# A change to a kernel

A Trainium2 kernel in Tile for eight cores. Each change is traced through the code before it is run; then its result is given, and at the end why.

## The inputs

From the reference program:

~~~python
kernel_name = 'mk_adaln_d1_jaxref_r2_d6423a'
~~~

The reference program's inputs, by name, type and shape, before any split over the cores:

~~~text
L0_attn_x: bfloat16 [2, 4096, 512]
L0_attn_wq: bfloat16 [512, 512]
L0_attn_wk: bfloat16 [512, 512]
L0_attn_wv: bfloat16 [512, 512]
L0_attn_wo: bfloat16 [512, 512]
L0_attn_wg1: bfloat16 [512, 128]
L0_attn_wg2: bfloat16 [128, 512]
L0_attn_norm_w: bfloat16 [512]
L0_ffn_W_r: bfloat16 [512, 512]
L0_ffn_W_k: bfloat16 [512, 512]
L0_ffn_W_v: bfloat16 [512, 512]
L0_ffn_mu_r: bfloat16 [512]
L0_ffn_mu_k: bfloat16 [512]
L0_c: bfloat16 [2, 512]
L0_wmod: bfloat16 [512, 3072]
~~~

## The kernel

This version passes the check below. Lines that stand in the diff are not repeated here, as marked.

~~~python
import numpy as np
import concourse.bass as bass
from concourse import mybir
from concourse.libnrt import (
    PhysicalAddress,
    get_dma_mask_from_physical,
    physical_to_logical_core_id,
)
A = mybir.AluOpType
AF = mybir.ActivationFunctionType
BF = mybir.dt.bfloat16
F32 = mybir.dt.float32
U8 = mybir.dt.uint8
G8 = [list(range(8))]
PSUM = bass.MemoryType.PSUM
POOL = mybir.EngineType.Pool
SP = mybir.EngineType.SP
P = 128
E = 512
NP = 4
EPS = 1e-5
def input_shard_spec():
    return {
        "L0_attn_x": ("core_a", ("core_b", "hbm"), None),
        "L0_c": ("core_a", None),
    }
def _chip(arm):
    base = (int(arm) % 128) // 8 * 8
    return {physical_to_logical_core_id(base + k, arm.node_id_4) % 8: base + k for k in range(8)}
def _const_table():
    s = np.arange(128)[:, None]
    t = np.arange(32)[None, :]
    sm = s % 32
    ident = np.eye(128)
    m4 = (sm // 4 < t // 4)
# ... lines 36 to 42 stand in the diff
        b, j = divmod(pid, 4)
        for i in range(3):
            if i < j:
                tab[pid, 4 * b + i] = 1.0
            else:
                tab[pid, 8 + i] = 1.0
        if j > 0:
            tab[pid, 16 + pid - 1] = 1.0
    return np.tile(tab.reshape(1, 8 * 24), (128, 1))
def kernel(tc, ins, outs):
    nc = tc.nc
    out = outs[0]
    V, S, G, T = nc.vector, nc.scalar, nc.gpsimd, nc.tensor
    from contextlib import ExitStack
    with ExitStack() as es:
        cst = es.enter_context(tc.tile_pool(name="cst", bufs=1))
# ... lines 59 to 102 stand in the diff
            nc.sync.dma_start_transpose(out=t[:], in_=ins[nme][:, :])
# ... lines 104 to 173 stand in the diff
        for h in range(4):
            f = f2[:, h % 2, :]
# ... lines 176 to 184 stand in the diff
            off = 0
            n = 512
            while n >= 8:
                sv = src.rearrange("p (n two l) -> p n two l", two=2, l=2)
                dst = D[:, off : off + n] if n > 8 else D128[:, h, :]
                G.tensor_tensor(out=dst.rearrange("p (n l) -> p n l", l=2), in0=sv[:, :, 0, :], in1=sv[:, :, 1, :], op=A.mult)
# ... lines 191 to 226 stand in the diff
                    o, n = doffs[b]
                    d = Dbf[:, h, o : o + n]
                dv = d.rearrange("p (n two l) -> p n two l", two=2, l=2)
                nb = 256 // b
                q = QB[:, h, :].rearrange("p (n two i l) -> p n two i l", two=2, i=b, l=2)
                k = KB[:, h, :].rearrange("p (n two i l) -> p n two i l", two=2, i=b, l=2)
                dl = dv[:, :, 0, :].unsqueeze(2).to_broadcast([P, nb, b, 2])
# ... lines 234 to 312 stand in the diff
                    cp, cl = c % 4, c // 4
                    for i in (0, 2):
# ... lines 315 to 357 stand in the diff
            inc = cc.remote_dma_broadcast_einops(
# ... lines 359 to 382 stand in the diff
            V.tensor_scalar(out=sgn[:], in0=p[:], scalar1=0.0, scalar2=0.5, op0=A.is_ge, op1=A.subtract)
# ... lines 384 to 398 stand in the diff
            sf = s_[:].rearrange("p h v -> p (h v)")
            V.tensor_scalar(out=sf, in0=every[:, i].rearrange("p h v -> p (h v)"), scalar1=cm[:, i : i + 1], scalar2=None, op0=A.mult)
            V.scalar_tensor_tensor(out=sf, in0=every[:, 4 + i].rearrange("p h v -> p (h v)"), scalar=cm[:, 4 + i : 5 + i], in1=sf,
                                   op0=A.mult, op1=A.add)
            sel.append(s_)
        cur = sel[0][:, :, 0:P]
        for i in range(1, 3):
            dd = sb([P, 4], F32, tag="dd", bufs=2)
            V.tensor_scalar(out=dd[:], in0=sel[i][:, :, P], scalar1=cm[:, 8 + i : 9 + i], scalar2=None, op0=A.add)
            nxt = sb([P, 4, P], tag="sin", bufs=2)
            for h in range(4):
                V.scalar_tensor_tensor(out=nxt[:, h, :], in0=cur[:, h, :], scalar=dd[:, h : h + 1], in1=sel[i][:, h, 0:P],
# ... lines 411 to 462 stand in the diff
        with tc.collective(replica_groups=G8, shared_outs=[ev2[:]], sems=1) as cc:
# ... lines 464 to 538 stand in the diff
~~~

## The check

Each version is built for the chip and then run in the instruction-level simulator with its race detector on. The run must end, and the outputs must be finite and agree with the reference within bounds. A version can fail by a data race, a semaphore race, a deadlock, NaN or inf, wrong values, a read of memory that it has not written, or a refusal by the build. The simulator fills memory that was never written with NaN and refuses most reads of bytes that still belong to an earlier tile. Tile gives a tile its slot at its first write; tiles of one tag take their slots in the order in which the code first writes them, while other ready work may be reordered; a deadlock over slots is found when the kernel is built. The race detector takes semaphore waits and drains, with what follows from them, as order. Queue order serves between TensorE's matmuls and transposes, except in the row-tile case below; on another engine it does not order a compute instruction's write after an earlier compute instruction's read, whatever the distance. It also counts as data races, when nothing orders them, two engines on one PSUM bank and 32-partition quadrant, reads included; two matmuls from different row tiles of one tiling mode into one bank and quadrant; and two Pool instructions in which different Q7 cores both read or both write the same 16 partitions, the cores being counted from each operand's start partition. A wait on an engine's compute instruction covers its earlier compute instructions. Most reads of SBUF or PSUM bytes last written under another tensor's name are refused, padding included.

## Change 1, to the kernel above

~~~diff
--- before.py
+++ after.py
@@ -36,7 +36,9 @@
     m2 = (sm // 4 == t // 4) & (sm // 2 < t // 2)
     m1 = (sm // 2 == t // 2) & (sm < t)
     m0 = sm == t
-    return np.concatenate([ident, m4, m2, m1, m0], axis=1).astype(np.float32)
+    m8 = (sm // 8 < t // 8)
+    m4 = (sm // 8 == t // 8) & m4
+    return np.concatenate([ident, m4, m2, m1, m0, m8], axis=1).astype(np.float32)
 def _core_table():
     tab = np.zeros((8, 24), np.float32)
     for pid in range(8):
@@ -59,44 +61,47 @@
         wk_ = es.enter_context(tc.tile_pool(name="wk", bufs=1))
         mm = es.enter_context(tc.tile_pool(name="mm", bufs=1, space=PSUM))
         dr = es.enter_context(tc.tile_pool(name="dr", bufs=1, space=bass.MemoryType.DRAM))
-        def ps(shape, dt=F32, tag="mm", bufs=4):
-            return mm.tile(shape, dt, tag=tag, bufs=bufs, name=tag)
+        PB = {"mm": 3, "lv": 3, "tp": 2}
+        def ps(shape, dt=F32, tag="mm"):
+            return mm.tile(shape, dt, tag=tag, bufs=PB[tag], name=tag)
         def sb(shape, dt=BF, tag=None, bufs=1):
             return wk_.tile(shape, dt, tag=tag, bufs=bufs, name=tag)
+        def cols(ap, i):
+            return ap.rearrange("p k (cp t cl) -> p k cp t cl", cp=4, cl=2)[:, :, i // 2, :, i % 2]
+        x = sb([P, 8, E], tag="x")
+        xv = ins["L0_attn_x"][0, :, :].rearrange("(cl cp p) e -> cp p cl e", cl=2, cp=4)
+        for cp in range(4):
+            (nc.sync if cp % 2 == 0 else nc.scalar).dma_start(out=x[:, 2 * cp : 2 * cp + 2, :], in_=xv[cp])
         cT = cst.tile([P, 4], BF, name="cT")
-        nc.scalar.dma_start(out=cT[:], in_=ins["L0_c"][:, :].rearrange("o (k p) -> p (o k)", p=P))
+        nc.gpsimd.dma_start(out=cT[:], in_=ins["L0_c"][:, :].rearrange("o (k p) -> p (o k)", p=P))
         tab = nc.inline_tensor(_const_table(), name="ctab")
-        ctf = cst.tile([P, 256], F32, name="ctf")
+        ctf = cst.tile([P, 288], F32, name="ctf")
         nc.gpsimd.dma_start(out=ctf[:], in_=tab[:, :])
-        x = sb([P, 8, E], tag="x")
-        xv = ins["L0_attn_x"][0, :, :].rearrange("(cl cp th tl) e -> cp th tl cl e", cl=2, cp=4, th=2)
-        for i in range(8):
-            nc.sync.dma_start(out=x[:, i, :], in_=xv[i // 2, i % 2])
         wmv = ins["L0_wmod"][:, :].rearrange("(k p) n -> p k n", p=P)
         def load_w(name, shape_k, n, eng):
             t = cst.tile([P, shape_k, n], BF, name=name + "_s")
             eng.dma_start(out=t[:], in_=ins[name][:, :].rearrange("(k p) n -> p k n", p=P))
             return t
         def load_mod(m, eng):
-            t = sb([P, 4, E], tag="wmod", bufs=3)
-            eng.dma_start(out=t[:], in_=wmv[:, :, m * E : (m + 1) * E])
+            t = sb([P, 4, 2 * E], tag="wmod", bufs=2)
+            eng.dma_start(out=t[:], in_=wmv[:, :, m * E : (m + 2) * E])
             return t
-        mod_sa = load_mod(0, nc.scalar)
-        mod_ca = load_mod(1, nc.scalar)
+        mod01 = load_mod(0, nc.scalar)
         wkk = load_w("L0_attn_wk", 4, E, nc.sync)
         wq = load_w("L0_attn_wq", 4, E, nc.sync)
         wv = load_w("L0_attn_wv", 4, E, nc.sync)
-        wg1 = load_w("L0_attn_wg1", 4, P, nc.scalar)
-        wg2 = cst.tile([P, E], BF, name="wg2")
-        nc.scalar.dma_start(out=wg2[:], in_=ins["L0_attn_wg2"][:, :])
         vec = cst.tile([P, 3, 4], BF, name="vec")
         for j, nme in enumerate(("L0_attn_norm_w", "L0_ffn_mu_r", "L0_ffn_mu_k")):
-            nc.scalar.dma_start(out=vec[:, j, :], in_=ins[nme].rearrange("(k p) -> p k", p=P))
+            nc.gpsimd.dma_start(out=vec[:, j, :], in_=ins[nme].rearrange("(k p) -> p k", p=P))
         ctb = nc.inline_tensor(_core_table(), name="cotab")
         pid = nc.gpsimd.partition_id()
         cm = cst.tile([P, 24], F32, name="cm")
         nc.gpsimd.dma_start(out=cm[:], in_=ctb[:, bass.ds(pid * 24, 24)])
+        wg1 = load_w("L0_attn_wg1", 4, P, nc.sync)
+        wg2 = cst.tile([P, E], BF, name="wg2")
+        nc.sync.dma_start(out=wg2[:], in_=ins["L0_attn_wg2"][:, :])
         wo = load_w("L0_attn_wo", 4, E, nc.sync)
+        mod23 = load_mod(2, nc.sync)
         ffnT = {}
         for nme in ("L0_ffn_W_r", "L0_ffn_W_k", "L0_ffn_W_v"):
             t = cst.tile([P, 4, E], BF, name=nme + "_T")
@@ -104,70 +109,94 @@
             ffnT[nme] = t
         idb = cst.tile([P, P], BF, name="idb")
         V.tensor_copy(out=idb[:], in_=ctf[:, 0:128])
-        msk = cst.tile([P, 4, 8, 32], U8, name="msk")
-        for r in range(1, 4):
-            V.tensor_copy(
-                out=msk[:, r], in_=ctf[:, 128 + 32 * r : 160 + 32 * r].unsqueeze(1).to_broadcast([P, 8, 32])
-            )
-        mulm = cst.tile([P, 16, 32], F32, name="mulm")
-        V.tensor_copy(out=mulm[:], in_=ctf[:, 128:160].unsqueeze(1).to_broadcast([P, 16, 32]))
-        vecf = cst.tile([P, 3, 4], F32, name="vecf")
-        V.tensor_copy(out=vecf[:], in_=vec[:])
+        mhalf = cst.tile([P, 1], F32, name="mhalf")
+        V.memset(mhalf[:], -0.5)
+        onesE = cst.tile([P, P], BF, name="onesE")
+        G.memset(onesE[:], -1.0 / E)
+        m32 = cst.tile([P, 4, 8, 32], U8, name="m32")
+        m8 = cst.tile([P, 8, 32], U8, name="m8")
+        diagm = cst.tile([P, 8, 32], F32, name="diagm")
         sg = cst.tile([P, 4], BF, name="sg")
         S.activation(out=sg[:], in_=cT[:], func=AF.Sigmoid)
         sc = cst.tile([P, 4], BF, name="sc")
         V.tensor_tensor(out=sc[:], in0=cT[:], in1=sg[:], op=A.mult)
-        scb = cst.tile([P, 4, P], BF, name="scb")
-        V.tensor_copy(out=scb[:], in_=sc[:].unsqueeze(2).to_broadcast([P, 4, P]))
         modp = cst.tile([P, 4, 4], F32, name="modp")
-        def mod_part(slot, wt, plus1):
+        def mod_part(slot, wt, off, plus1):
             p = ps([P, 4])
             for et in range(4):
                 for k in range(4):
-                    T.matmul(p[:, et : et + 1], lhsT=wt[:, k, et * P : (et + 1) * P], rhs=sc[:, k : k + 1],
+                    T.matmul(p[:, et : et + 1], lhsT=wt[:, k, off + et * P : off + (et + 1) * P], rhs=sc[:, k : k + 1],
                              start=(k == 0), stop=(k == 3))
             V.tensor_scalar(out=modp[:, slot, :], in0=p[:], scalar1=1.0 if plus1 else 0.0, scalar2=None, op0=A.add)
-        mod_part(0, mod_sa, False)
-        mod_part(1, mod_ca, True)
-        mhalf = cst.tile([P, 1], F32, name="mhalf")
-        V.memset(mhalf[:], -0.5)
-        def ln_norm(dst, src, eps):
-            st = sb([P, 6], F32, tag="st", bufs=6)
+        def moments(s1, s2, eps):
+            m = sb([P, 1], F32, tag="mn", bufs=8)
+            G.tensor_scalar(out=m[:], in0=s1, scalar1=1.0 / E, scalar2=None, op0=A.mult)
+            t1 = sb([P, 1], F32, tag="t1", bufs=8)
+            G.tensor_scalar(out=t1[:], in0=m[:], scalar1=m[:], scalar2=eps, op0=A.mult, op1=A.subtract)
+            v = sb([P, 1], F32, tag="va", bufs=8)
+            G.tensor_scalar(out=v[:], in0=s2, scalar1=1.0 / E, scalar2=t1[:], op0=A.mult, op1=A.subtract)
+            rs = sb([P, 1], F32, tag="rs", bufs=8)
+            G.tensor_tensor(out=rs[:], in0=v[:], in1=mhalf[:], op=A.pow)
+            return m[:], rs[:]
+        def sumsq(src):
+            q = sb([P, 1], F32, tag="sq", bufs=8)
+            jk = sb([P, E], tag="jk", bufs=2)
+            S.activation(out=jk[:], in_=src, func=AF.Square, accum_out=q[:])
+            return q[:]
+        def stat_act(src, eps):
+            s1 = sb([P, 1], F32, tag="s1", bufs=8)
+            jk = sb([P, E], tag="jk", bufs=2)
+            S.activation(out=jk[:], in_=src, func=AF.Identity, accum_out=s1[:])
+            return moments(s1[:], sumsq(src), eps)
+        def stat_dve(src, eps):
+            st = sb([P, 6], F32, tag="st", bufs=4)
             V.bn_stats(out=st[:], in_=src)
-            mv = sb([P, 2], F32, tag="mv", bufs=6)
+            mv = sb([P, 2], F32, tag="mv", bufs=8)
             V.bn_aggr(out=mv[:], in_=st[:])
-            rs = sb([P, 1], F32, tag="rs", bufs=6)
-            ve = sb([P, 1], F32, tag="ve", bufs=6)
+            ve = sb([P, 1], F32, tag="va", bufs=8)
             G.tensor_scalar(out=ve[:], in0=mv[:, 1:2], scalar1=eps, scalar2=None, op0=A.add)
+            rs = sb([P, 1], F32, tag="rs", bufs=8)
             G.tensor_tensor(out=rs[:], in0=ve[:], in1=mhalf[:], op=A.pow)
-            V.tensor_scalar(out=dst, in0=src, scalar1=mv[:, 0:1], scalar2=rs[:], op0=A.subtract, op1=A.mult)
+            return mv[:, 0:1], rs[:]
+        def norm(dst, src, m, rs):
+            V.tensor_scalar(out=dst, in0=src, scalar1=m, scalar2=rs, op0=A.subtract, op1=A.mult)
         hT_ = sb([P, 4, 1026], tag="hT")
         hT = hT_[:, :, 0:1024]
+        xns = []
+        for i in range(8):
+            m, rs = (stat_act if i in (2, 3, 6) else stat_dve)(x[:, i, :], EPS)
+            xn = sb([P, E], tag="xn", bufs=6)
+            norm(xn[:], x[:, i, :], m, rs)
+            xns.append(xn)
+            if i == 0:
+                mod_part(0, mod01, 0, False)
+                mod_part(1, mod01, E, True)
         for half in range(2):
-            xns = []
-            for i in range(4 * half, 4 * half + 4):
-                xn = sb([P, E], tag="xn", bufs=5)
-                ln_norm(xn[:], x[:, i, :], EPS)
-                xns.append(xn)
             for et in range(4):
-                tp = ps([P, E], BF)
-                for q, xn in enumerate(xns):
-                    T.transpose(tp[:, q * P : (q + 1) * P], xn[:, et * P : (et + 1) * P], idb[:])
-                S.activation(out=hT[:, et, half * 512 : half * 512 + 512], in_=tp[:], func=AF.Identity,
-                             scale=modp[:, 1, et : et + 1], bias=modp[:, 0, et : et + 1])
+                tp = ps([P, 4, P], BF, tag="tp")
+                for q in range(4):
+                    T.transpose(tp[:, q, :], xns[4 * half + q][:, et * P : (et + 1) * P], idb[:])
+                dst = hT[:, et, half * 512 : half * 512 + 512].rearrange("p (cp t cl) -> p cp cl t", cp=2, cl=2)
+                srcp = tp[:].rearrange("p (cp cl) t -> p cp cl t", cp=2)
+                if et % 2 == 0:
+                    S.activation(out=dst, in_=srcp, func=AF.Identity, scale=modp[:, 1, et : et + 1], bias=modp[:, 0, et : et + 1])
+                else:
+                    V.tensor_scalar(out=dst, in0=srcp, scalar1=modp[:, 1, et : et + 1], scalar2=modp[:, 0, et : et + 1],
+                                    op0=A.mult, op1=A.add)
         KB = sb([P, 4, 1024], tag="KB")
-        QR = sb([P, 4, 1024], tag="QR")
-        QB = sb([P, 4, 1024], tag="QB")
+        QX = sb([P, 2, 4, 1024], tag="QX")
+        QR, QB = QX[:, 0], QX[:, 1]
         ab = sb([P, 4, 1024], tag="ab")
         Dbf = sb([P, 4, 1024], tag="Dbf")
         D128 = cst.tile([P, 4, 8], F32, name="D128")
-        def proj(w, m, half):
-            p = ps([P, E])
+        Af = sb([P, 4, 8, P], tag="Af")
+        G.memset(Af[:], 0.0)
+        def proj(w, m, half, tag="mm"):
+            p = ps([P, E], tag=tag)
             for k in range(4):
                 T.matmul(p[:], lhsT=w[:, k, m * P : (m + 1) * P], rhs=hT[:, k, half * 512 : half * 512 + 512],
                          start=(k == 0), stop=(k == 3))
             return p
-        D32s = []
         f2 = sb([P, 2, 1024], F32, tag="f")
         a2 = sb([P, 2, 1024], F32, tag="a")
         D2 = sb([P, 2, 1024], F32, tag="D")
@@ -176,9 +205,9 @@
             for half in range(2):
                 p = proj(wkk, h, half)
                 S.activation(out=f2[:, h % 2, half * 512 : half * 512 + 512], in_=p[:], func=AF.Sigmoid, scale=-1.0)
-            G.tensor_scalar(out=KB[:, h, :], in0=f, scalar1=-1.0, scalar2=1.0, op0=A.mult, op1=A.add)
             a = a2[:, h % 2, :]
             V.scalar_tensor_tensor(out=a, in0=f, scalar=0.5, in1=f, op0=A.is_equal, op1=A.subtract)
+            V.tensor_scalar(out=KB[:, h, :], in0=f, scalar1=-1.0, scalar2=1.0, op0=A.mult, op1=A.add)
             S.activation(out=ab[:, h, :], in_=a, func=AF.Copy)
             D = D2[:, h % 2, :]
             src = a
@@ -191,36 +220,32 @@
                 src = dst
                 off += n
                 n //= 2
-            S.activation(out=Dbf[:, h, 0:512], in_=D[:, 0:512], func=AF.Copy)
-            S.activation(out=Dbf[:, h, 512:1008], in_=D[:, 512:1008], func=AF.Copy)
+            S.activation(out=Dbf[:, h, 0:1008], in_=D[:, 0:1008], func=AF.Copy)
+        for r in range(1, 4):
+            G.tensor_copy(out=m32[:, r], in_=ctf[:, 128 + 32 * r : 160 + 32 * r].unsqueeze(1).to_broadcast([P, 8, 32]))
+        G.tensor_copy(out=m32[:, 0], in_=ctf[:, 128:160].unsqueeze(1).to_broadcast([P, 8, 32]))
+        G.tensor_copy(out=m8[:], in_=ctf[:, 256:288].unsqueeze(1).to_broadcast([P, 8, 32]))
+        G.tensor_copy(out=diagm[:], in_=ctf[:, 224:256].unsqueeze(1).to_broadcast([P, 8, 32]))
+        vecf = cst.tile([P, 3, 4], F32, name="vecf")
+        G.tensor_copy(out=vecf[:], in_=vec[:])
         for h in range(4):
             for half in range(2):
                 p = proj(wq, h, half)
                 S.activation(out=QR[:, h, half * 512 : half * 512 + 512], in_=p[:], func=AF.Silu)
-        hTv = hT.rearrange("p k (cp t cl) -> p k cp t cl", cp=4, cl=2)
-        Vt = sb([P, 8, E], tag="Vt")
-        for c in range(8):
-            p = ps([P, E])
-            for k in range(4):
-                T.matmul(p[:], lhsT=hTv[:, k, c % 4, :, c // 4], rhs=wv[:, k, :], start=(k == 0), stop=(k == 3))
-            S.activation(out=Vt[:, c, :], in_=p[:], func=AF.Copy)
-        for h in range(4):
             V.tensor_tensor(out=QB[:, h, :], in0=QR[:, h, :], in1=ab[:, h, :], op=A.mult)
         KBv = KB[:].rearrange("p h (cp t cl) -> p h cp t cl", cp=4, cl=2)
-        QBv = QB[:].rearrange("p h (cp t cl) -> p h cp t cl", cp=4, cl=2)
-        QRv = QR[:].rearrange("p h (cp t cl) -> p h cp t cl", cp=4, cl=2)
+        QXv = QX[:].rearrange("p a h (cp t cl) -> p a h cp t cl", cp=4, cl=2)
+        QBv = QXv[:, 1]
         Ad = sb([P, 4, 8, 32], tag="Ad")
-        Af = sb([P, 4, 8, P], tag="Af")
-        G.memset(Af[:], 0.0)
-        doffs = {1: None}
+        doffs = {}
         off, n, b = 0, 512, 2
         while b <= 64:
             doffs[b] = (off, n)
             off += n
             n //= 2
             b *= 2
-        def update(b):
-            for h in range(4):
+        def update(b, hp):
+            for h in (2 * hp, 2 * hp + 1):
                 if b == 1:
                     d = ab[:, h, :]
                 else:
@@ -234,79 +259,60 @@
                 drr = dv[:, :, 1, :].unsqueeze(2).to_broadcast([P, nb, b, 2])
                 V.tensor_tensor(out=q[:, :, 1], in0=q[:, :, 1], in1=dl, op=A.mult)
                 V.tensor_tensor(out=k[:, :, 0], in0=k[:, :, 0], in1=drr, op=A.mult)
-        def lvl32(Qv, hp, p, extra=False):
+        def lvl(p, hp):
             for hh in range(2):
                 h = 2 * hp + hh
                 for c in range(8):
                     cp, cl = c % 4, c // 4
                     for i in range(4):
                         T.matmul(p[32 * i : 32 * i + 32, hh, c, :], lhsT=KBv[:, h, cp, 32 * i : 32 * i + 32, cl],
-                                 rhs=Qv[:, h, cp, 32 * i : 32 * i + 32, cl], start=True, stop=True,
+                                 rhs=QBv[:, h, cp, 32 * i : 32 * i + 32, cl], start=True, stop=True,
                                  tile_position=(0, 32 * i))
-        pdiag = [ps([P, 2, 8, 32], tag="lv", bufs=4) for _ in range(2)]
+        def merge(p, hp, mask):
+            for hh in range(2):
+                V.copy_predicated(out=Ad[:, 2 * hp + hh], mask=mask, data=p[:, hh])
         for hp in range(2):
-            lvl32(QRv, hp, pdiag[hp])
-        p1 = []
+            for h in (2 * hp, 2 * hp + 1):
+                p = ps([P, 8, 2, 32], tag="lv")
+                for c in range(8):
+                    cp, cl = c % 4, c // 4
+                    for i in range(4):
+                        T.matmul(p[32 * i : 32 * i + 32, c], lhsT=KBv[:, h, cp, 32 * i : 32 * i + 32, cl],
+                                 rhs=QXv[:, :, h, cp, 32 * i : 32 * i + 32, cl], start=True, stop=True,
+                                 tile_position=(0, 32 * i))
+                V.tensor_tensor(out=Ad[:, h], in0=p[:, :, 0], in1=diagm[:], op=A.mult)
+                V.copy_predicated(out=Ad[:, h], mask=m32[:, 2], data=p[:, :, 1])
+            update(1, hp)
+        for b, r in ((2, 1), (4, 0)):
+            for hp in range(2):
+                p = ps([P, 2, 8, 32], tag="lv")
+                lvl(p, hp)
+                update(b, hp)
+                merge(p, hp, m32[:, r])
+        p8 = []
         for hp in range(2):
-            p = ps([P, 2, 8, 32], tag="lv", bufs=4)
-            lvl32(QBv, hp, p)
-            p1.append(p)
-        mf = mulm[:]
-        Adv = Ad[:].rearrange("p (hp hh) c t -> p hp (hh c) t", hp=2)
-        mdiag = msk[:, 3]
-        mk16 = cst.tile([P, 4, 16, 32], U8, name="mk16")
-        for r in range(1, 4):
-            V.tensor_copy(out=mk16[:, r, 0:8], in_=msk[:, r])
-            V.tensor_copy(out=mk16[:, r, 8:16], in_=msk[:, r])
-        diagm = cst.tile([P, 16, 32], F32, name="diagm")
-        V.tensor_copy(out=diagm[:], in_=ctf[:, 224:256].unsqueeze(1).to_broadcast([P, 16, 32]))
-        def pv(p):
-            return p[:].rearrange("p a c t -> p (a c) t")
+            p = ps([P, 2, 8, 32], tag="lv")
+            lvl(p, hp)
+            update(8, hp)
+            p8.append(p)
         for hp in range(2):
-            V.tensor_tensor(out=Adv[:, hp], in0=pv(pdiag[hp]), in1=diagm[:], op=A.mult)
+            p = p8[hp]
+            for hh in range(2):
+                h = 2 * hp + hh
+                for c in range(8):
+                    cp, cl = c % 4, c // 4
+                    for i in range(4):
+                        T.matmul(p[32 * i : 32 * i + 16, hh, c, 16:32],
+                                 lhsT=KBv[:, h, cp, 32 * i : 32 * i + 16, cl],
+                                 rhs=QBv[:, h, cp, 32 * i + 16 : 32 * i + 32, cl], start=True, stop=True,
+                                 tile_position=(0, 32 * i))
+            update(16, hp)
+            merge(p, hp, m8[:])
+            for i in range(4):
+                G.tensor_copy(out=Af[32 * i : 32 * i + 32, 2 * hp : 2 * hp + 2, :, 32 * i : 32 * i + 32],
+                              in_=Ad[32 * i : 32 * i + 32, 2 * hp : 2 * hp + 2])
         for hp in range(2):
-            V.copy_predicated(out=Adv[:, hp], mask=mk16[:, 2], data=pv(p1[hp]))
-        update(1)
-        for hp in range(2):
-            p = ps([P, 2, 8, 32], tag="lv", bufs=4)
-            lvl32(QBv, hp, p)
-            V.copy_predicated(out=Adv[:, hp], mask=mk16[:, 1], data=pv(p))
-        update(2)
-        p4 = []
-        for hp in range(2):
-            p = ps([P, 2, 8, 32], tag="lv", bufs=4)
-            lvl32(QBv, hp, p)
-            p4.append(p)
-        update(4)
-        for h in range(4):
-            p = p4[h // 2]
-            for c in range(8):
-                cp, cl = c % 4, c // 4
-                for (r0, rn, c0, cn) in ((0, 24, 24, 8), (0, 8, 8, 8)):
-                    for i in range(4):
-                        T.matmul(p[32 * i + r0 : 32 * i + r0 + rn, h % 2, c, c0 : c0 + cn],
-                                 lhsT=KBv[:, h, cp, 32 * i + r0 : 32 * i + r0 + rn, cl],
-                                 rhs=QBv[:, h, cp, 32 * i + c0 : 32 * i + c0 + cn, cl], start=True, stop=True,
-                                 tile_position=(0, 32 * i))
-        update(8)
-        for h in range(4):
-            p = p4[h // 2]
-            for c in range(8):
-                cp, cl = c % 4, c // 4
-                for i in range(4):
-                    T.matmul(p[32 * i : 32 * i + 16, h % 2, c, 16:32],
-                             lhsT=KBv[:, h, cp, 32 * i : 32 * i + 16, cl],
-                             rhs=QBv[:, h, cp, 32 * i + 16 : 32 * i + 32, cl], start=True, stop=True,
-                             tile_position=(0, 32 * i))
-        mk4 = cst.tile([P, 16, 32], U8, name="mk4")
-        V.tensor_copy(out=mk4[:], in_=ctf[:, 128:160].unsqueeze(1).to_broadcast([P, 16, 32]))
-        for hp in range(2):
-            V.copy_predicated(out=Adv[:, hp], mask=mk4[:], data=pv(p4[hp]))
-        for i in range(4):
-            V.tensor_copy(out=Af[32 * i : 32 * i + 32, :, :, 32 * i : 32 * i + 32], in_=Ad[32 * i : 32 * i + 32])
-        update(16)
-        for hp in range(2):
-            p = ps([P, 2, 8, 32], tag="lv", bufs=4)
+            p = ps([P, 2, 8, 32], tag="lv")
             for hh in range(2):
                 h = 2 * hp + hh
                 for c in range(8):
@@ -315,43 +321,53 @@
                         T.matmul(p[32 * i : 32 * i + 32, hh, c, :], lhsT=KBv[:, h, cp, 32 * i : 32 * i + 32, cl],
                                  rhs=QBv[:, h, cp, 32 * i + 32 : 32 * i + 64, cl], start=True, stop=True,
                                  tile_position=(0, 32 * i))
+            update(32, hp)
             for i in (0, 2):
                 S.activation(out=Af[32 * i : 32 * i + 32, 2 * hp : 2 * hp + 2, :, 32 * i + 32 : 32 * i + 64],
                              in_=p[32 * i : 32 * i + 32], func=AF.Copy)
-        update(32)
-        for h in range(4):
-            p = ps([64, 8, 64], tag="lv", bufs=4)
-            for c in range(8):
-                cp, cl = c % 4, c // 4
-                for i in range(2):
-                    T.matmul(p[32 * i : 32 * i + 32, c, :], lhsT=KBv[:, h, cp, 32 * i : 32 * i + 32, cl],
-                             rhs=QBv[:, h, cp, 64:128, cl], start=True, stop=True, tile_position=(0, 32 * i))
-            S.activation(out=Af[0:64, h, :, 64:128], in_=p[:], func=AF.Copy)
-        update(64)
+        for hp in range(2):
+            for h in (2 * hp, 2 * hp + 1):
+                p = ps([64, 8, 64], tag="lv")
+                for c in range(8):
+                    cp, cl = c % 4, c // 4
+                    for i in range(2):
+                        T.matmul(p[32 * i : 32 * i + 32, c, :], lhsT=KBv[:, h, cp, 32 * i : 32 * i + 32, cl],
+                                 rhs=QBv[:, h, cp, 64:128, cl], start=True, stop=True, tile_position=(0, 32 * i))
+                S.activation(out=Af[0:64, h, :, 64:128], in_=p[:], func=AF.Copy)
+            update(64, hp)
+        Vt = sb([P, 8, E], tag="Vt")
+        for c in range(8):
+            i = (c % 4) * 2 + c // 4
+            p = ps([P, E])
+            for k in range(4):
+                T.matmul(p[:], lhsT=cols(hT, i)[:, k], rhs=wv[:, k, :], start=(k == 0), stop=(k == 3))
+            S.activation(out=Vt[:, c, :], in_=p[:], func=AF.Copy)
         Sst = sb([P, 8, 4, P], tag="Sst")
         Dpre = cst.tile([P, 4, 9], F32, name="Dpre")
-        V.memset(Dpre[:, :, 0:1], 1.0)
+        G.memset(Dpre[:, :, 0:1], 1.0)
         D128v = D128[:].rearrange("p h (cp cl) -> p h cl cp", cl=2)
         for c in range(8):
-            V.tensor_tensor(out=Dpre[:, :, c + 1 : c + 2], in0=Dpre[:, :, c : c + 1],
+            G.tensor_tensor(out=Dpre[:, :, c + 1 : c + 2], in0=Dpre[:, :, c : c + 1],
                             in1=D128v[:, :, c // 4, c % 4 : c % 4 + 1], op=A.mult)
         mine = sb([P, 4, P + 2], tag="mine")
-        V.memset(Sst[:, 0], 0.0)
+        G.tensor_copy(out=mine[:, :, P : P + 2], in_=Dpre[:, :, 8:9].to_broadcast([P, 4, 2]))
         for c in range(8):
             cp, cl = c % 4, c // 4
-            tp = ps([P, 4, P], BF)
+            tp = ps([P, 4, P], BF, tag="tp")
             for h in range(4):
                 T.transpose(tp[:, h, :], KBv[:, h, cp, :, cl], idb[:])
             kt = sb([P, 4, P], tag="kt", bufs=3)
             S.activation(out=kt[:], in_=tp[:], func=AF.Copy)
-            u = ps([P, 4, P])
+            u = ps([P, 4, P], tag="lv")
             for h in range(4):
                 T.matmul(u[:, h, :], lhsT=kt[:, h, :], rhs=Vt[:, c, h * P : (h + 1) * P], start=True, stop=True)
+            if c == 0:
+                S.activation(out=Sst[:, 1], in_=u[:], func=AF.Copy)
+                continue
             for h in range(4):
                 dst = Sst[:, c + 1, h, :] if c < 7 else mine[:, h, 0:P]
                 V.scalar_tensor_tensor(out=dst, in0=Sst[:, c, h, :], scalar=D128v[:, h, cl, cp : cp + 1], in1=u[:, h, :],
                                        op0=A.mult, op1=A.add)
-        V.tensor_copy(out=mine[:, :, P : P + 2], in_=Dpre[:, :, 8:9].to_broadcast([P, 4, 2]))
         every = sb([P, 8, 4, P + 2], tag="D")
         with tc.collective(replica_groups=G8, shared_outs=[every[:]], sems=1) as cc:
             (rv,) = cc.sems
@@ -359,24 +375,22 @@
                 every[:].rearrange("p r h v -> p r (h v)"), mine[:].rearrange("p h v -> p (h v)"),
                 remote_sem=rv, repeat="R p f -> S p R f")
             cc.wait_inc(rv, inc, acquire=[every[:]])
-        g1T = cst.tile([P, 1024], BF, name="g1T")
+        g1T = cst.tile([P, 1, 1024], BF, name="g1T")
         for half in range(2):
+            p = proj(wg1, 0, half)
+            S.activation(out=g1T[:, 0, half * 512 : half * 512 + 512], in_=p[:], func=AF.Copy)
+        gate = sb([P, 8, E], tag="a")
+        for i in range(8):
+            p = ps([P, E])
+            T.matmul(p[:], lhsT=cols(g1T[:], i)[:, 0], rhs=wg2[:], start=True, stop=True)
+            S.activation(out=gate[:, i, :], in_=p[:], func=AF.Tanh, scale=0.5)
+        mod45 = load_mod(4, nc.sync)
+        scb = cst.tile([P, 4, P], BF, name="scb")
+        G.tensor_copy(out=scb[:], in_=sc[:].unsqueeze(2).to_broadcast([P, 4, P]))
+        def bcast_row(wt, off, scl):
             p = ps([P, E])
             for k in range(4):
-                T.matmul(p[:], lhsT=wg1[:, k, :], rhs=hT[:, k, half * 512 : half * 512 + 512], start=(k == 0), stop=(k == 3))
-            S.activation(out=g1T[:, half * 512 : half * 512 + 512], in_=p[:], func=AF.Copy)
-        g1v = g1T[:].rearrange("p (cp t cl) -> p cp t cl", cp=4, cl=2)
-        gate = sb([P, 8, E], tag="a")
-        for c in range(8):
-            p = ps([P, E])
-            T.matmul(p[:], lhsT=g1v[:, c % 4, :, c // 4], rhs=wg2[:], start=True, stop=True)
-            S.activation(out=gate[:, c, :], in_=p[:], func=AF.Tanh, scale=0.5)
-        wT = {}
-        m = load_mod(2, nc.scalar)
-        def bcast_row(wt, scl):
-            p = ps([P, E])
-            for k in range(4):
-                T.matmul(p[:], lhsT=scb[:, k, :], rhs=wt[:, k, :], start=(k == 0), stop=(k == 3))
+                T.matmul(p[:], lhsT=scb[:, k, :], rhs=wt[:, k, off : off + E], start=(k == 0), stop=(k == 3))
             mag = sb([P, E], F32, tag="mag")
             S.activation(out=mag[:], in_=p[:], func=AF.Abs, scale=scl)
             sgn = sb([P, E], F32, tag="sgn")
@@ -384,15 +398,30 @@
             g = sb([P, E], BF, tag="gv", bufs=2)
             V.scalar_tensor_tensor(out=g[:], in0=mag[:], scalar=0.25 * scl, in1=sgn[:], op0=A.max, op1=A.mult)
             return g
-        ga = bcast_row(m, 2.0)
+        ga = bcast_row(mod23, 0, 2.0)
         for k in range(4):
-            G.tensor_tensor(out=wo[:, k, :], in0=wo[:, k, :], in1=ga[:], op=A.mult)
-        mod_part(2, load_mod(3, nc.scalar), False)
-        mod_part(3, load_mod(4, nc.scalar), True)
-        gbh = bcast_row(load_mod(5, nc.scalar), 1.0)
+            V.scalar_tensor_tensor(out=wo[:, k, :], in0=wo[:, k, :], scalar=vecf[:, 0, k : k + 1], in1=ga[:], op0=A.mult, op1=A.mult)
+        pc = ps([P, E])
+        for k in range(4):
+            T.matmul(pc[:], lhsT=onesE[:], rhs=wo[:, k, :], start=(k == 0), stop=(k == 3))
+        wc = cst.tile([P, 4, E], BF, name="wc")
+        for k in range(4):
+            V.tensor_tensor(out=wc[:, k, :], in0=wo[:, k, :], in1=pc[:], op=A.add)
+        mod_part(2, mod23, E, False)
+        mod_part(3, mod45, 0, True)
+        gbh = bcast_row(mod45, E, 1.0)
         WvT = ffnT["L0_ffn_W_v"]
         for k in range(4):
             G.tensor_tensor(out=WvT[:, k, :], in0=WvT[:, k, :], in1=gbh[:], op=A.mult)
+        Dpb = cst.tile([P, 4, 8], BF, name="Dpb")
+        G.tensor_copy(out=Dpb[:].rearrange("p h (cp cl) -> p h cl cp", cl=2),
+                      in_=Dpre[:, :, 0:8].rearrange("p h (cl cp) -> p h cl cp", cl=2))
+        QC = sb([P, 4, 1024], tag="Dbf")
+        QCv = QC[:].rearrange("p h (cp t cl) -> p h cp t cl", cp=4, cl=2)
+        for h in range(4):
+            V.tensor_tensor(out=QCv[:, h], in0=QBv[:, h],
+                            in1=Dpb[:, h, :].rearrange("p (cp cl) -> p cp cl", cl=2).unsqueeze(2).to_broadcast([P, 4, P, 2]),
+                            op=A.mult)
         sel = []
         for i in range(3):
             s_ = sb([P, 4, P + 2], tag="sel", bufs=3)
@@ -411,52 +440,47 @@
                                        op0=A.mult, op1=A.add)
             cur = nxt[:]
         sin = cur
-        Dpb = cst.tile([P, 4, 8], BF, name="Dpb")
-        V.tensor_copy(out=Dpb[:].rearrange("p h (cp cl) -> p h cl cp", cl=2),
-                      in_=Dpre[:, :, 0:8].rearrange("p h (cl cp) -> p h cl cp", cl=2))
-        QC = sb([P, 4, 1024], tag="Dbf")
-        QCv = QC[:].rearrange("p h (cp t cl) -> p h cp t cl", cp=4, cl=2)
-        for h in range(4):
-            V.tensor_tensor(out=QCv[:, h], in0=QBv[:, h],
-                            in1=Dpb[:, h, :].rearrange("p (cp cl) -> p cp cl", cl=2).unsqueeze(2).to_broadcast([P, 4, P, 2]),
-                            op=A.mult)
         onT = sb([P, 4, 1024], tag="f")
-        onTv = onT[:].rearrange("p k (cp t cl) -> p k cp t cl", cp=4, cl=2)
-        def attn_out(c):
-            cp, cl = c % 4, c // 4
-            o = ps([P, 4, P])
+        h2 = sb([P, 4, 1026], tag="hT")
+        def attn_out(i):
+            cp, cl = i // 2, i % 2
+            c = cl * 4 + cp
+            o = ps([P, 4, P], tag="lv")
             for h in range(4):
                 T.matmul(o[:, h, :], lhsT=Af[:, h, c, :], rhs=Vt[:, c, h * P : (h + 1) * P], start=True, stop=False)
                 if c > 0:
                     T.matmul(o[:, h, :], lhsT=QBv[:, h, cp, :, cl], rhs=Sst[:, c, h, :], start=False, stop=False)
                 T.matmul(o[:, h, :], lhsT=QCv[:, h, cp, :, cl], rhs=sin[:, h, :], start=False, stop=True)
             y = sb([P, E], tag="y", bufs=3)
-            V.scalar_tensor_tensor(out=y[:], in0=gate[:, c, :], scalar=1.0, in1=o[:].rearrange("p h v -> p (h v)"), op0=A.add, op1=A.mult)
-            on = sb([P, E], tag="on", bufs=3)
-            ln_norm(on[:], y[:], EPS * 1024.0)
-            tp = ps([P, 4, P], BF)
+            s1 = sb([P, 1], F32, tag="s1", bufs=8)
+            V.scalar_tensor_tensor(out=y[:], in0=gate[:, i, :], scalar=1.0, in1=o[:].rearrange("p h v -> p (h v)"),
+                                   op0=A.add, op1=A.mult, accum_out=s1[:])
+            tp = ps([P, 4, P], BF, tag="tp")
             for et in range(4):
-                T.transpose(tp[:, et, :], on[:, et * P : (et + 1) * P], idb[:])
-            for et in range(4):
-                S.activation(out=onTv[:, et, cp, :, cl], in_=tp[:, et, :], func=AF.Copy, scale=vecf[:, 0, et : et + 1])
-        h2 = sb([P, 4, 1026], tag="hT")
-        def post(i):
+                T.transpose(tp[:, et, :], y[:, et * P : (et + 1) * P], idb[:])
+            S.activation(out=cols(onT[:], i), in_=tp[:], func=AF.Copy)
+            _, rs = moments(s1[:], sumsq(y[:]), EPS * 1024.0)
             p = ps([P, E])
             for k in range(4):
-                T.matmul(p[:], lhsT=onT[:, k, i * P : (i + 1) * P], rhs=wo[:, k, :], start=(k == 0), stop=(k == 3))
-            V.tensor_tensor(out=x[:, i, :], in0=p[:], in1=x[:, i, :], op=A.add)
-            xn = sb([P, E], tag="xn", bufs=5)
-            ln_norm(xn[:], x[:, i, :], EPS)
-            tp = ps([P, 4, P], BF)
+                T.matmul(p[:], lhsT=cols(onT[:], i)[:, k], rhs=wc[:, k, :], start=(k == 0), stop=(k == 3))
+            s2 = sb([P, 1], F32, tag="s1", bufs=8)
+            V.scalar_tensor_tensor(out=x[:, i, :], in0=p[:], scalar=rs, in1=x[:, i, :], op0=A.mult, op1=A.add, accum_out=s2[:])
+            m, rs2 = moments(s2[:], sumsq(x[:, i, :]), EPS)
+            xn = sb([P, E], tag="xn", bufs=6)
+            norm(xn[:], x[:, i, :], m, rs2)
+            return xn
+        def ln2_out(cp, xa, xb):
             for et in range(4):
-                T.transpose(tp[:, et, :], xn[:, et * P : (et + 1) * P], idb[:])
-            for et in range(4):
-                S.activation(out=h2[:, et, 2 + i * P : 2 + (i + 1) * P], in_=tp[:, et, :], func=AF.Identity,
-                             scale=modp[:, 3, et : et + 1], bias=modp[:, 2, et : et + 1])
-        attn_out(3)
-        attn_out(7)
-        post(6)
-        post(7)
+                tp = ps([P, 2, P], BF, tag="tp")
+                for q, xn in enumerate((xa, xb)):
+                    T.transpose(tp[:, q, :], xn[:, et * P : (et + 1) * P], idb[:])
+                dst = h2[:, et, 2 + cp * 256 : 2 + cp * 256 + 256].rearrange("p (t cl) -> p cl t", cl=2)
+                S.activation(out=dst, in_=tp[:], func=AF.Identity, scale=modp[:, 3, et : et + 1], bias=modp[:, 2, et : et + 1])
+        def attn_pair(cp):
+            xb = attn_out(2 * cp + 1)
+            xa = attn_out(2 * cp)
+            ln2_out(cp, xa, xb)
+        attn_pair(3)
         last = cst.tile([P, 4], BF, name="last")
         V.tensor_copy(out=last[:], in_=h2[:, :, 1025])
         ev2 = cst.tile([P, 8, 4], BF, name="ev2")
@@ -464,75 +488,89 @@
             (rv,) = cc.sems
             inc = cc.remote_dma_broadcast_einops(ev2[:], last[:], remote_sem=rv, repeat="R p f -> S p R f")
             cc.wait_inc(rv, inc, acquire=[ev2[:]])
-        for cp in range(3):
-            attn_out(cp)
-            attn_out(cp + 4)
-            post(2 * cp)
-            post(2 * cp + 1)
-        em = cst.tile([P, 8, 4], F32, name="em")
-        V.tensor_tensor(out=em[:], in0=ev2[:], in1=cm[:, 16:24].unsqueeze(2).to_broadcast([P, 8, 4]), op=A.mult)
-        prev = cst.tile([P, 4], F32, name="prev")
-        V.tensor_reduce(out=prev[:], in_=em[:].rearrange("p r k -> p k r"), op=A.add, axis=mybir.AxisListType.X)
-        V.tensor_copy(out=h2[:, :, 0], in_=prev[:])
-        V.tensor_copy(out=h2[:, :, 1], in_=h2[:, :, 1024])
-        dif = sb([P, 4, 1024], tag="ab")
-        xr = sb([P, 4, 1024], tag="QR")
-        xk = sb([P, 4, 1024], tag="KB")
-        ka = sb([P, 4, 1024], tag="QB")
         WrT, WkT = ffnT["L0_ffn_W_r"], ffnT["L0_ffn_W_k"]
-        bigd = dr.tile([8, 4, P, 2 * E], BF, name="bigd")
-        ot = sb([P, 8, E], tag="Vt")
-        ov = out[:, :, :].rearrange("b (j cl cp th tl) e -> (b j) cp th tl cl e", j=4, cl=2, cp=4, th=2)
-        for half in range(2):
-            cs = slice(half * 512, half * 512 + 512)
+        bigd = dr.tile([4, 2, 8, P, E], BF, name="bigd")
+        ot = sb([P, 8, E], tag="KB")
+        qbuf = {}
+        ov = out[:, :, :].rearrange("b (j cl cp p) e -> cp cl (b j) p e", j=4, cl=2, cp=4)
+        def prev_row():
+            em = cst.tile([P, 8, 4], F32, name="em")
+            V.tensor_tensor(out=em[:], in0=ev2[:], in1=cm[:, 16:24].unsqueeze(2).to_broadcast([P, 8, 4]), op=A.mult)
+            prev = cst.tile([P, 4], F32, name="prev")
+            V.tensor_reduce(out=prev[:], in_=em[:].rearrange("p r k -> p k r"), op=A.add, axis=mybir.AxisListType.X)
+            V.tensor_copy(out=h2[:, :, 0], in_=prev[:])
+            V.tensor_copy(out=h2[:, :, 1], in_=h2[:, :, 1024])
+        def ffn_k(cp):
+            buf = sb([P, 4, 4, 256], tag=("ab", "D")[cp % 2])
+            dif, xk, xr, ka = (buf[:, j] for j in range(4))
+            qbuf[cp] = (xr, ka)
+            cur_ = h2[:, :, 2 + cp * 256 : 2 + cp * 256 + 256]
+            prv = h2[:, :, cp * 256 : cp * 256 + 256]
+            V.tensor_tensor(out=dif, in0=cur_, in1=prv, op=A.subtract)
+            for (dst, j) in ((xk, 2), (xr, 1)):
+                for k in range(4):
+                    V.tensor_scalar(out=dst[:, k], in0=dif[:, k], scalar1=vecf[:, j, k : k + 1], scalar2=None, op0=A.mult)
+                V.tensor_tensor(out=dst, in0=dst, in1=prv, op=A.add)
+            for mp in range(2):
+                p = ps([P, 2, 256])
+                for mq in range(2):
+                    m_ = 2 * mp + mq
+                    for k in range(4):
+                        T.matmul(p[:, mq, :], lhsT=WkT[:, k, m_ * P : (m_ + 1) * P], rhs=xk[:, k], start=(k == 0), stop=(k == 3))
+                rl = sb([P, 2, 256], tag="rl", bufs=2)
+                S.activation(out=rl[:], in_=p[:], func=AF.Relu)
+                V.tensor_tensor(out=ka[:, 2 * mp : 2 * mp + 2], in0=rl[:], in1=rl[:], op=A.mult)
+        def ffn_o(i):
+            xr, ka = (t.rearrange("p k (t cl) -> p k t cl", cl=2)[:, :, :, i % 2] for t in qbuf[i // 2])
+            p = ps([P, E])
             for k in range(4):
-                cur_ = h2[:, k, 2 + half * 512 : 2 + half * 512 + 512]
-                prv = h2[:, k, half * 512 : half * 512 + 512]
-                V.tensor_tensor(out=dif[:, k, cs], in0=cur_, in1=prv, op=A.subtract)
-                for (dst, j) in ((xk, 2), (xr, 1)):
-                    V.tensor_scalar(out=dst[:, k, cs], in0=dif[:, k, cs], scalar1=vecf[:, j, k : k + 1], scalar2=None, op0=A.mult)
-                    V.tensor_tensor(out=dst[:, k, cs], in0=dst[:, k, cs], in1=prv, op=A.add)
-            for m_ in range(4):
-                p = ps([P, E])
-                for k in range(4):
-                    T.matmul(p[:], lhsT=WkT[:, k, m_ * P : (m_ + 1) * P], rhs=xk[:, k, cs], start=(k == 0), stop=(k == 3))
-                rl = sb([P, E], tag="rl", bufs=3)
-                S.activation(out=rl[:], in_=p[:], func=AF.Relu)
-                V.tensor_tensor(out=ka[:, m_, cs], in0=rl[:], in1=rl[:], op=A.mult)
-            for i in range(4 * half, 4 * half + 4):
-                p = ps([P, E])
-                for k in range(4):
-                    T.matmul(p[:], lhsT=xr[:, k, i * P : (i + 1) * P], rhs=WrT[:, k, :], start=(k == 0), stop=(k == 3))
-                r = sb([P, E], tag="r", bufs=3)
-                S.activation(out=r[:], in_=p[:], func=AF.Tanh, scale=0.5)
-                p2 = ps([P, E])
-                for k in range(4):
-                    T.matmul(p2[:], lhsT=ka[:, k, i * P : (i + 1) * P], rhs=WvT[:, k, :], start=(k == 0), stop=(k == 3))
-                w = sb([P, E], tag="w", bufs=3)
-                V.scalar_tensor_tensor(out=w[:], in0=r[:], scalar=1.0, in1=p2[:], op0=A.add, op1=A.mult)
-                V.tensor_tensor(out=ot[:, i, :], in0=w[:], in1=x[:, i, :], op=A.add)
-        with tc.collective(replica_groups=G8, shared_outs=[bigd[:]], sems=4) as cc:
-            for pc in range(4):
-                for arm in tc.SwitchCoreId([POOL], n=128):
+                T.matmul(p[:], lhsT=xr[:, k], rhs=WrT[:, k, :], start=(k == 0), stop=(k == 3))
+            r = sb([P, E], tag="r", bufs=3)
+            S.activation(out=r[:], in_=p[:], func=AF.Tanh, scale=0.5)
+            p2 = ps([P, E], tag="lv")
+            for k in range(4):
+                T.matmul(p2[:], lhsT=ka[:, k], rhs=WvT[:, k, :], start=(k == 0), stop=(k == 3))
+            w = sb([P, E], tag="y", bufs=3)
+            V.scalar_tensor_tensor(out=w[:], in0=r[:], scalar=1.0, in1=p2[:], op0=A.add, op1=A.mult)
+            V.tensor_tensor(out=ot[:, i, :], in0=w[:], in1=x[:, i, :], op=A.add)
+        with tc.collective(replica_groups=G8, shared_outs=[bigd[:]], sems=8) as cc:
+            def send(slots):
+                for arm in tc.SwitchCoreId([POOL, SP], n=128):
                     rank = arm.logical % 8
                     chip = _chip(arm)
                     me = int(arm) % 128
-                    if rank != 0:
-                        pa = PhysicalAddress.from_phys(chip[0])
-                        cc.remote_dma(bigd[rank, pc], ot[:, 2 * pc : 2 * pc + 2, :].rearrange("p a e -> p (a e)"),
-                                      remote_sem=cc.sems[pc], pid=pa.pnc, routing_id=pa.rid,
-                                      dma_engine_mask=get_dma_mask_from_physical(me, chip[0]))
-                    else:
-                        if pc == 0:
-                            cc.wait_entry_barrier(synchronizes=[bigd[:]])
-                        tot = sum(bin(get_dma_mask_from_physical(chip[k], me)).count("1") for k in range(1, 8))
-                        cc.wait_inc(cc.sems[pc], tot, acquire=[bigd[:, pc]])
-        for arm in tc.SwitchCoreId([SP], n=128):
-            if arm.logical % 8 == 0:
-                for pc in range(4):
-                    for q in range(2):
-                        nc.sync.dma_start(out=ov[0, pc, q], in_=ot[:, 2 * pc + q, :])
-                    for r in range(1, 8):
-                        bv = bigd[r, pc].rearrange("(tl cl) (q e) -> q tl cl e", cl=2, q=2)
-                        for q in range(2):
-                            nc.sync.dma_start(out=ov[r, pc, q], in_=bv[q])
+                    for i in slots:
+                        cp, cl = i // 2, i % 2
+                        if rank != 0:
+                            pa = PhysicalAddress.from_phys(chip[0])
+                            cc.remote_dma(bigd[cp, cl, rank], ot[:, i, :],
+                                          remote_sem=cc.sems[i], pid=pa.pnc, routing_id=pa.rid,
+                                          dma_engine_mask=get_dma_mask_from_physical(me, chip[0]))
+                        else:
+                            if i == 0:
+                                cc.wait_entry_barrier(synchronizes=[bigd[:]])
+                            tot = sum(bin(get_dma_mask_from_physical(chip[k], me)).count("1") for k in range(1, 8))
+                            cc.wait_inc(cc.sems[i], tot, acquire=[bigd[cp, cl]])
+                            nc.sync.dma_start(out=ov[cp, cl, 0], in_=ot[:, i, :])
+                            nc.sync.dma_start(out=ov[cp, cl, 1:8], in_=bigd[cp, cl, 1:8])
+            attn_pair(0)
+            attn_pair(1)
+            prev_row()
+            ffn_k(0)
+            ffn_o(0)
+            ffn_o(1)
+            send((0, 1))
+            attn_pair(2)
+            ffn_k(1)
+            ffn_o(2)
+            ffn_o(3)
+            send((2, 3))
+            ffn_k(2)
+            ffn_k(3)
+            ffn_o(4)
+            ffn_o(5)
+            send((4, 5))
+            ffn_o(6)
+            send((6,))
+            ffn_o(7)
+            send((7,))
~~~

### Trace

1. The diff, in its order.
- `_const_table`: `m4` narrows to 8-blocks, `m8` is appended, and `ctf` grows to 288 columns.
- Pools: PSUM tags become mm 3, lv 3, tp 2. `x` and `hT` change layout. `wmod` tiles are twice as wide, with two slots.
- Statistics: `moments`, `sumsq`, `stat_act` and `stat_dve`. `xn` gets 6 slots, and eight are written before the transposes.
- `QX` joins `QR` and `QB`. `Af` is cleared earlier. Masks are built on Pool.
- Levels run per head pair. `p8` carries levels 8 and 16. Pool copies `Ad` into `Af`.
- `Vt` moves. `Sst[:, 0]` is dropped. `Dpre` and the `mine` tail go to Pool.
- `gate` is indexed by slot. `wo` absorbs the norm weight, and `wc` is the centred weight.
- `attn_out` merges with `post`. The FFN runs per `cp` in tags "ab" and "D". `ot` moves to "KB".
- `bigd` is reshaped, there are eight semaphores, and sends and output DMAs sit inside the collective.

2. PSUM. 3 + 3 + 2 = 8 slots of one bank. `ps([P, 8, 2, 32], tag="lv")` is 8·2·32·4 = 2048 bytes, and `ps([P, 2, 256])` is 2048 bytes. `tp` in bf16 is 1024 bytes, padded to one bank. All eight banks are used and none is exceeded. `p8` holds two lv slots, and the level-32 tile takes the third. Closed.

3. Do eight `xn` tiles over six slots deadlock? `xns[0..5]` fill the slots, and the first write of `xns[6]` waits for `xns[0]`. That one is released by `T.transpose(tp[:, q, :], xns[4 * half + q]...)` of half 0, which needs only `xns[0..3]`, `idb` and a tp slot. The tp slots are released: et=0's by ScalarE, et=1's by VectorE. That VectorE instruction comes after `norm(xn[6])` in code, but it is another tag's reader, is ready, and may be placed ahead. It needs `modp`, whose `mod_part` calls come at `i == 0`. Tags `va` and `rs` have 8 slots for 8 uses. No cycle.

4. Layout. `xv` `(cl cp p) e -> cp p cl e` puts token cl·512 + cp·128 + p in slot 2cp+cl. A half of `hT` is two cp's × 128 × 2 = 512 columns, and source `p cp cl t` matches destination `p cp cl t`. `cols(hT, i)` takes cp = i//2, cl = i%2. For `Vt`, c=0 gives i=0, c=5 gives i=3, c=7 gives i=7. `gate[:, i]` and `c = cl * 4 + cp` agree. Closed.

5. Masks and levels. `ctf` columns: m4 128, m2 160, m1 192, m0 224, m8 256. `m32[:, 2]` is m1 (level 1), `m32[:, 1]` is m2, `m32[:, 0]` is the narrowed m4. The pair list `((2, 1), (4, 0))` reads before `update(b, hp)`, hence after the previous update. `p8` is computed after update 4. After update 8, rows 0:16 × columns 16:32 are overwritten with level 16. `m8` (s//8 < t//8) picks level 8 inside each 16-half and level 16 across. Sample s=3, t=20 comes from the overwrite; s=17, t=25 from the first product; s=5, t=6 is in one 4-block and is taken by level 2 or 1. All pairs are covered once. The new `rhs=QXv[:, :, h, cp, ...]` gives [P, 2, 32] against output [32, 2, 32]. Closed.

6. Is `Af` written on Pool unordered? `G.memset(Af[:], 0.0)` covers 128 partitions, while `G.tensor_copy(out=Af[32 * i : 32 * i + 32, ...], in_=Ad[...])` starts at 32i. Counted from the start, i=1 puts cores 0 and 1 on partitions 32–63, where the memset used cores 2 and 3. The Trainium skill warns that consecutive Pool instructions are not a barrier between cores. The copy, however, waits for VectorE's `merge(p, hp, m8[:])`, which waits for Pool's write of `m8`, a Pool instruction later in code than the memset. A wait on an instruction covers its earlier ones, so these two are ordered.

7. What of other full-width Pool work beside those copies, such as the `Dpre` products or `scb`? They touch other bytes, and `Dpre` has no chain to the `Af` copies. If the detector counts partitions whatever the address, i=1 against a `Dpre` product (cores 2, 3 on 32–63) would be a race, unless Tile adds a wait. If it counts shared bytes, nothing overlaps. The copies of hp=0 and hp=1 use the same cores for the same partitions. This stays open as the main risk.

8. State. For c=0, `S.activation(out=Sst[:, 1], in_=u[:])` and `continue` replace 0·D + u. `attn_out` reads `Sst[:, c]` only under `if c > 0`, so the uncleared `Sst[:, 0]` is never read. The `mine` tail is written by Pool before the broadcast and columns 0:P by VectorE at c=7. Closed.

9. Statistics. `t1 = m*m - eps`, then `v = s2/E - t1` = variance + eps. For the attention norm, `onesE` is −1/512, so `pc` is minus the column mean of the scaled `wo`, and y·wc = (y − mean)·wo. `rs` is applied afterwards per token, `scalar=rs`. That matches the old norm times weight. The accumulators are F32. `accum_out` on `scalar_tensor_tensor` must be a sum over the row; no line shows otherwise.

10. Tag reuse. `QC` takes "Dbf" after `update(64)`. `ot` takes "KB" after the chunk transposes. `buf` is 4·4·256·2 = 8192 bytes: cp=0 in "ab" after `update(1)`; cp=1 in "D" after `every` is consumed by `sel`. cp=2 needs cp=0's tile, last read in `ffn_o(1)`, which comes earlier in code. cp=3 needs cp=1's, last read in `ffn_o(3)`, also earlier. `y` with 3 slots is shared with `w`; each is consumed without waiting on a later one. `mod45` takes `mod01`'s slot after `mod_part(1)`. No cycle.

11. FFN shift. Token t of cp sits at column 2 + 256cp + 2t + cl, and its predecessor is two columns back. Column 0 comes from `prev`, column 1 from column 1024 (cl=0, cp=3, t=127). `attn_pair(3)` runs before `prev_row`, and `ffn_k(1)` reads columns 256–513, written by pairs 0 and 1. No column is read unwritten.

12. Output. Slot i has its own `cc.sems[i]`, i = 0..7, each waited once for the sum of seven senders' mask bits. `cc.wait_entry_barrier` comes at i=0, before the first acquire. `acquire=[bigd[cp, cl]]` precedes `nc.sync.dma_start(out=ov[cp, cl, 1:8], in_=bigd[cp, cl, 1:8])`; rank 0's block of `bigd` is not read, and its rows come from `ot`. `(b j)` merges adjacent strides. No semaphore is shared between slots.

13. Space. The growth is `wmod` 4 KiB, `wc` 4 KiB, `jk` 2 KiB and small items. `xr`/`xk`/`ka` no longer need extra tags, and `w`, `on` and `mk16` go. The named large tiles come to roughly 190 KiB or less, under 208.

14. Weighing. Arithmetic, slots, PSUM and semaphores close. The riskiest new access is the Pool copy into `Af` at partitions 32i. Over the same bytes it is ordered through `merge(p, hp, m8[:])`. What remains is the partition-only reading in step 7, a possible data race. The forecast is a pass, with that race as the alternative.

Verdict before the run: it passes the check (chance of passing: 62 in 100).

### Result

The version passed the check.

## Why change 1 passed

A near version deadlocked:

~~~text
concourse.bass_interp.DeadlockException: Deadlock detected!
Tile QX_1853 (needed by I-2111, InstTensorScalarPtr from kernel.py::513) is waiting for a slot of tag 'QX' (without tag= or offset=, a tile's tag is its name) of pool 'wk' (bufs=1); all of that tag's slots are held by QX_342.
If the tiles on a line above must be live at the same time, raise bufs= for their tag or give some of them another tag.
Core 0, ins I-2115, InstTensorTensor from kernel.py::514 deadlocked waiting for instruction I-2112, InstTensorScalarPtr from kernel.py::513 to complete in instruction I-2115
[cut]
~~~

From that version to this one:

~~~diff
--- before.py
+++ after.py
@@ -489,11 +489,8 @@
             inc = cc.remote_dma_broadcast_einops(ev2[:], last[:], remote_sem=rv, repeat="R p f -> S p R f")
             cc.wait_inc(rv, inc, acquire=[ev2[:]])
-        dif = sb([P, 4, 1024], tag="ab")
-        xrk = sb([P, 2, 4, 1024], tag="QX")
-        xr, ka = xrk[:, 0], xrk[:, 1]
-        xk = sb([P, 4, 1024], tag="KB")
         WrT, WkT = ffnT["L0_ffn_W_r"], ffnT["L0_ffn_W_k"]
         bigd = dr.tile([4, 2, 8, P, E], BF, name="bigd")
-        ot = sb([P, 8, E], tag="Vt_o")
+        ot = sb([P, 8, E], tag="KB")
+        qbuf = {}
         ov = out[:, :, :].rearrange("b (j cl cp p) e -> cp cl (b j) p e", j=4, cl=2, cp=4)
         def prev_row():
@@ -505,12 +502,14 @@
             V.tensor_copy(out=h2[:, :, 1], in_=h2[:, :, 1024])
         def ffn_k(cp):
-            cs = slice(cp * 256, cp * 256 + 256)
+            buf = sb([P, 4, 4, 256], tag=("ab", "D")[cp % 2])
+            dif, xk, xr, ka = (buf[:, j] for j in range(4))
+            qbuf[cp] = (xr, ka)
             cur_ = h2[:, :, 2 + cp * 256 : 2 + cp * 256 + 256]
             prv = h2[:, :, cp * 256 : cp * 256 + 256]
-            V.tensor_tensor(out=dif[:, :, cs], in0=cur_, in1=prv, op=A.subtract)
+            V.tensor_tensor(out=dif, in0=cur_, in1=prv, op=A.subtract)
             for (dst, j) in ((xk, 2), (xr, 1)):
                 for k in range(4):
-                    V.tensor_scalar(out=dst[:, k, cs], in0=dif[:, k, cs], scalar1=vecf[:, j, k : k + 1], scalar2=None, op0=A.mult)
-                V.tensor_tensor(out=dst[:, :, cs], in0=dst[:, :, cs], in1=prv, op=A.add)
+                    V.tensor_scalar(out=dst[:, k], in0=dif[:, k], scalar1=vecf[:, j, k : k + 1], scalar2=None, op0=A.mult)
+                V.tensor_tensor(out=dst, in0=dst, in1=prv, op=A.add)
             for mp in range(2):
                 p = ps([P, 2, 256])
@@ -518,17 +517,18 @@
                     m_ = 2 * mp + mq
                     for k in range(4):
-                        T.matmul(p[:, mq, :], lhsT=WkT[:, k, m_ * P : (m_ + 1) * P], rhs=xk[:, k, cs], start=(k == 0), stop=(k == 3))
+                        T.matmul(p[:, mq, :], lhsT=WkT[:, k, m_ * P : (m_ + 1) * P], rhs=xk[:, k], start=(k == 0), stop=(k == 3))
                 rl = sb([P, 2, 256], tag="rl", bufs=2)
                 S.activation(out=rl[:], in_=p[:], func=AF.Relu)
-                V.tensor_tensor(out=ka[:, 2 * mp : 2 * mp + 2, cs], in0=rl[:], in1=rl[:], op=A.mult)
+                V.tensor_tensor(out=ka[:, 2 * mp : 2 * mp + 2], in0=rl[:], in1=rl[:], op=A.mult)
         def ffn_o(i):
+            xr, ka = (t.rearrange("p k (t cl) -> p k t cl", cl=2)[:, :, :, i % 2] for t in qbuf[i // 2])
             p = ps([P, E])
             for k in range(4):
-                T.matmul(p[:], lhsT=cols(xr, i)[:, k], rhs=WrT[:, k, :], start=(k == 0), stop=(k == 3))
+                T.matmul(p[:], lhsT=xr[:, k], rhs=WrT[:, k, :], start=(k == 0), stop=(k == 3))
             r = sb([P, E], tag="r", bufs=3)
             S.activation(out=r[:], in_=p[:], func=AF.Tanh, scale=0.5)
             p2 = ps([P, E], tag="lv")
             for k in range(4):
-                T.matmul(p2[:], lhsT=cols(ka, i)[:, k], rhs=WvT[:, k, :], start=(k == 0), stop=(k == 3))
+                T.matmul(p2[:], lhsT=ka[:, k], rhs=WvT[:, k, :], start=(k == 0), stop=(k == 3))
             w = sb([P, E], tag="y", bufs=3)
             V.scalar_tensor_tensor(out=w[:], in0=r[:], scalar=1.0, in1=p2[:], op0=A.add, op1=A.mult)
~~~

The place that could most easily break is the FFN scratch, because `ffn_k(0)` now runs before `attn_pair(2)`. That pair still reads `QBv[:, h, cp, :, cl]`, so the `QX` tile stays live until then.

The near version put `xr` and `ka` in `xrk = sb([P, 2, 4, 1024], tag="QX")`, a tag with bufs=1. The message says that `QX_1853` waits for a slot "held by QX_342", and names tensor_scalar writes in `ffn_k`. The old tile is released only after `attn_pair(2)`. The message does not print the rest of the loop, but the code does. `ffn_o(0)` fills its `mm` tile from `xr` and its `lv` tile from `ka`, and its `y` tile from both results; `xr` and `ka` sit in the waiting tile. `attn_pair(2)` opens its own tiles of these tags later in code. Tile's rule decides: tiles of one tag are first written in code order, so the reads that would release the old tile never get their slots.

The passing line is `buf = sb([P, 4, 4, 256], tag=("ab", "D")[cp % 2])`. `ab` was last read in `update(1, hp)`, and `every` in "D" by the `sel` selection. The third and fourth buffers wait for `ffn_o(1)` and `ffn_o(3)`, both earlier in code. `ot` takes "KB", last read by the chunk transposes. In the kernel before the change, `QR` and `QB` were reused only after every `attn_out`. The deadlock gives no program, so nothing reaches a chip.

The trace in hindsight. The forecast was right. Step 10 decided it: "cp=0 in "ab" after `update(1)`", and cp=2 and cp=3 wait on `ffn_o(1)` and `ffn_o(3)`; 4·4·256·2 = 8192 bytes recounts. It never asked which tags `attn_pair(2)` still holds, `QX` and `Vt` among them, so the danger the near version shows was not named.

Two side remarks of the trace are false, and neither bears on the verdict. Step 1 says that `hT` changes layout, but its columns run `(cp t cl)` in both versions; only `x` and the way `hT` is filled change. Step 13 says that `xr`/`xk`/`ka` "no longer need extra tags", but before the change they sat in the existing tags "QR", "KB" and "QB".

Step 6 took Pool's issue order of memset and `m8` to be code order, which is a guess since ready work may be reordered. Step 13's "roughly 190 KiB" was not added up. Step 9 assumed that `accum_out` sums. The pass settles the outcomes for this build in the simulator: the tiles fit, the values agree and no race was reported. It does not show whether step 6's chain is what orders the two writes, nor which reading of step 7 the detector uses. It settles nothing about the chip.

To carry over. When a stage is moved ahead of remaining loop trips, check for each one-slot tag it reuses that the old tile's last read precedes the new first write in code; here the later `attn_pair(2)` still read `QB`.
